# A change to a kernel

A Trainium2 kernel in raw Bass. Each change is traced through the code before it is run; then its result is given, and at the end why.

## The inputs

From the reference program:

~~~python
kernel_name = 'mk_macaron_d1_jaxref_r8_7ffc76'
~~~

The reference program's inputs, by name, type and shape:

~~~text
L0_attn_up_x: float32 [4, 1024, 128]
L0_attn_W_up: float32 [128, 256]
L0_attn_b_up: float32 [256]
L0_attn_conv_w: float32 [128, 3]
L0_attn_conv_b: float32 [128]
L0_attn_W_delta: float32 [128, 128]
L0_attn_b_delta: float32 [128]
L0_attn_W_B: float32 [128, 64]
L0_attn_b_B: float32 [64]
L0_attn_W_C: float32 [128, 64]
L0_attn_b_C: float32 [64]
L0_attn_A_log: float32 [128, 64]
L0_attn_D_skip: float32 [128]
L0_attn_W_down: float32 [128, 128]
L0_attn_b_down: float32 [128]
L0_ffn_gate_w: float32 [64, 128]
L0_ffn_gate_bias: float32 [64]
L0_ffn_Wg: float32 [64, 88, 128]
L0_ffn_Wu: float32 [64, 88, 128]
L0_ffn_Wd: float32 [64, 128, 88]
L0_ffn_Sg: float32 [176, 128]
L0_ffn_Su: float32 [176, 128]
L0_ffn_Sd: float32 [128, 176]
~~~

## The kernel

This version passes the check below. Parts that the changes do not touch are left out, as marked.

~~~python
from contextlib import ExitStack
import concourse.bass as bass
from concourse import mybir
F32 = mybir.dt.float32
F16 = mybir.dt.float16
ALU = mybir.AluOpType
ACT = mybir.ActivationFunctionType
AX_X = mybir.AxisListType.X
ds = bass.ds
P = 128
BATCH, SEQ = 4, 1024
TOKENS = BATCH * SEQ
BLK = 512
NBLK = TOKENS // BLK
HALVES = SEQ // BLK
SUB = BLK // P
HSLOTS = 4
HLAG = 3
# ... lines 19 to 27 stand in the diff
PER_GROUP = EXPERTS // GROUPS
ROUTED_ROWS = EXPERTS * INNER
ROWS = ROUTED_ROWS + SHARED
ROUTED_TILES = ROUTED_ROWS // P
TILES = -(-ROWS // P)
LAST = ROWS - (TILES - 1) * P
ROUTED_SCALE = 2.5
EPS = 1e-5
WS = 64.0
PAD = 1e30
GONE = -1e30
GPAD = GROUPS + KEEP_GROUPS
# ... lines 40 to 46 stand in the diff
            return ctx.enter_context(nc.sbuf_tensor(name, shape, dt))
        def sem(name):
            return ctx.enter_context(nc.semaphore(name))
        x = sb("x", [P, TOKENS])
# ... lines 51 to 57 stand in the diff
        F4 = sb("F4", [P, TOKENS])
        xh = F1[:, :].bitcast(F16)
        rwt = F2[:, :].bitcast(F16)
        delta = F1
        left, dx = F2, F2
        normed, conv_x = F3, F3
        gate = F4
        bs = sb("b_halves", [P, TOKENS], F16)
        cs = sb("c_halves", [P, TOKENS], F16)
        arena = sb("arena", [P, (4 + SLOTS) * SEQ])
        silu_g = [arena[:, k * BLK:(k + 1) * BLK] for k in range(2)]
        prod = [arena[:, (2 + k) * BLK:(3 + k) * BLK] for k in range(2)]
        hid = [arena[:, (4 + k) * BLK:(5 + k) * BLK] for k in range(2)]
        halves = arena[:, 6 * BLK:(6 + HSLOTS + TILES - ROUTED_TILES) * BLK].bitcast(F16)
# ... lines 72 to 92 stand in the diff
        cent, sq, xn = [cf[:, k * BLK:(k + 1) * BLK] for k in range(3)]
        sqs = [cf[:, k * BLK:(k + 1) * BLK] for k in range(2)]
        expo, score, choice, rest = [bf[:, k * NE:(k + 1) * NE] for k in range(4)]
# ... lines 96 to 111 stand in the diff
        s_aneg = sem("a_neg_ready")
        s_out = sem("out_stored")
        s_mean, s_cent, s_sq, s_var, s_rstd, s_rstd_ps, s_xn = map(sem, (
            "mean_ready", "centred", "squared", "var_ready", "rstd_ready", "rstd_spread", "normed"))
        m_mean, m_cent, m_sq, m_var, m_newton, m_rstd, m_rstd_ps, m_norm = map(sem, (
            "m_mean_ready", "m_centred", "m_squared", "m_var_ready", "m_newton_chain", "m_rstd_ready",
            "m_rstd_spread", "m_normed"))
        s_xhi, s_xlo = sem("x_high"), sem("x_low")
        s_logit, s_expo, s_rwp, s_rwt_ps, s_rwt = map(sem, (
            "logits_ready", "exp_ready", "routing_ready", "routing_transposed", "routing_stored"))
        s_vec = sem("vector_chain")
        s_g, s_u, s_rw, s_silu, s_prod, s_hid, s_hhi, s_hlo, s_dn, s_xadd = map(sem, (
            "gate_rows", "up_rows", "weight_rows", "silu_ready", "product_ready", "hidden_ready",
            "hidden_high", "hidden_low", "down_done", "x_updated"))
        s_l, s_r, s_lsb, s_gate, s_conv, s_x1, s_zd, s_zb, s_zc, s_abs, s_e, s_sp, s_rel, s_dl, s_dxs, \
            s_bh, s_ch, s_bl = map(sem, (
                "left_rows", "right_rows", "left_stored", "gate_stored", "conv_ready", "conv_x_ready",
                "delta_rows", "b_rows", "c_rows", "abs_ready", "exp_abs_ready", "log1p_ready", "relu_ready",
# ... lines 130 to 135 stand in the diff
        s_mix, s_xmix = sem("mixer_rows"), sem("x_mixed")
# ... lines 137 to 143 stand in the diff
        chunks = []
        for w, src, n in ((wg, wg_in, ROWS // 3), (wu, wu_in, ROWS // 3), (wd, wd_in, (TILES - 1) * P // 3)):
            for c in range(3):
                chunks.append((w, c * n, n, src[:, c * n:(c + 1) * n], P))
        chunks.append((wd, (TILES - 1) * P, P, wd_last, LAST))
        stage_of = [(F3, 0), (F3, 2048), (F4, 0), (F4, 2048)]
        def stage(c):
            buf, at = stage_of[c % 4]
# ... lines 152 to 175 stand in the diff
        def _(pe):
            for s in (s_dn, s_yacc, m_var):
                pe.sem_inc(s, CREDIT[s])
            def mm(dst, lhsT, rhs, start=True, stop=True):
                return pe.matmul(dst, lhsT, rhs, start=start, stop=stop)
            def column_of_rstd(t):
# ... lines 182 to 192 stand in the diff
                    for t in range(SUB):
                        i = mm(bank[:, 7, t * P:(t + 1) * P], column_of_rstd(t), eye[:, :])
                    i.then_inc(s_rstd_ps, 1)
                if place == AT_LOGITS:
                    pe.wait_ge(s_xn, r + 1)
                    for t in range(SUB):
                        i = mm(bank[:, 7, t * EXPERTS:(t + 1) * EXPERTS], xn[:, t * P:(t + 1) * P], gate_w_sb[:, :])
                    i.then_inc(s_logit, 1)
                if place == PREP:
# ... lines 202 to 214 stand in the diff
                    wh, wl = w[0][:, ds(j * P, P)], w[1][:, ds(j * P, P)]
                    mm(dst, wh, hi, True, False)
                    mm(dst, wh, lo, False, False)
                    return mm(dst, wl, hi, False, True)
                pe.wait_ge(s_silu, u + 1)
# ... lines 220 to 222 left out
            def down(j, u, slot, start=False, stop=False):
                pe.wait_ge(s_hlo, done(s_hlo, u))
                wh, wl = wd[0][:, ds(j * P, P)], wd[1][:, ds(j * P, P)]
                mm(bank[:, 6, :], wh, hid_hi[slot], start, False)
                mm(bank[:, 6, :], wh, hid_lo[slot], False, False)
# ... lines 228 to 233 stand in the diff
                base = layer * NBLK * TILES
                def tiles(blk, last=False):
                    u = base + blk * TILES
                    def step(q, j, k, start=False):
                        rows(blk, q + j, u + q + j, j % 2)
                        d = q + j - HLAG
                        if start:
                            pe.wait_ge(s_xadd, layer * NBLK + blk + 1)
# ... lines 242 to 254 left out
                    for k in range(HLAG):
                        if not last:
                            if k == 0:
                                weight_rows(blk + 1, layer * NBLK + blk + 1)
                                pe.wait_ge(s_xlo, done(s_xlo, layer * NBLK + blk + 1))
# ... lines 260 to 264 left out
                pe.wait_ge(s_xlo, done(s_xlo, layer * NBLK))
                for k in range(HLAG):
                    rows(0, k, base + k, k % 2)
                with pe.Fori(0, NBLK - 1) as blk:
                    tiles(blk)
                tiles(NBLK - 1, last=True)
            def mixer():
# ... lines 272 to 286 stand in the diff
                for n in range(NBLK):
                    pe.wait_ge(m_norm, n + 1)
                    for t in range(SUB):
                        i = mm(bank[:, 4 + n % 2, t * P:(t + 1) * P], column_of_rstd(n * SUB + t), eye[:, :])
                    i.then_inc(m_rstd_ps, 1)
                pe.wait_ge(m_norm, done(m_norm, NBLK - 1))
                with pe.Fori(0, BATCH) as b:
                    for h in range(HALVES):
                        n = b * HALVES + h
                        src = normed[:, ds(b * SEQ + h * BLK, BLK)]
                        pe.wait_ge(s_lsb, n + 1)
                        mm(bank[:, h, :], w_up_sb[:, 0:P], src).then_inc(s_l, 1)
                        pe.wait_ge(s_gate, n + 1)
                        mm(bank[:, 2 + h, :], w_up_sb[:, P:2 * P], src).then_inc(s_r, 1)
                pe.wait_ge(s_lsb, done(s_lsb, NBLK - 1))
                pe.wait_ge(s_gate, done(s_gate, NBLK - 1))
                with pe.Fori(0, BATCH) as b:
                    for h in range(HALVES):
                        n = b * HALVES + h
# ... lines 306 to 358 stand in the diff
                        pe.wait_ge(s_xmix, b * HALVES + h + 1)
                        mm(bank[:, h, :], w_down_sb[:, :], gate[:, ds(b * SEQ + h * BLK, BLK)]).then_inc(s_mix, 1)
            pe.wait_ge(s_x, 64)
            pe.wait_ge(s_small, SMALL)
            pe.wait_ge(s_const, NCONST)
            ffn(0)
            pe.wait_ge(s_xadd, NBLK + 1)
            mixer()
            pe.wait_ge(s_xmix, 2 + NBLK)
            ffn(1)
        @block.scalar
        def _(act):
            for s in (s_silu, s_lsb, s_gate, s_rel, s_crow, s_x1):
                act.sem_inc(s, CREDIT[s])
            def prepare(place, blk, r):
                if place == AT_SQUARE:
                    act.wait_ge(s_cent, r + 1)
                    act.activation(sq, cent, ACT.Square).then_inc(s_sq, 1)
                if place == AT_TANH:
                    act.wait_ge(s_xn, r + 1)
                    act.activation(xh[:, ds(blk * BLK, BLK)], xn, ACT.Copy).then_inc(s_xhi, 1)
                    act.wait_ge(s_logit, r + 1)
                    act.activation(expo, bank[:, 7, 0:NE], ACT.Tanh, scale=0.5).then_inc(s_expo, 1)
# ... lines 382 to 385 left out
            def silu(u, k):
                act.wait_ge(s_g, u + 1)
                act.wait_ge(s_prod, u + 1)
                act.activation(silu_g[k], bank[:, k, :], ACT.Silu, scale=1.0 / WS).then_inc(s_silu, 1)
            def high(u, k, slot):
                act.wait_ge(s_hid, done(s_hid, u))
                act.wait_ge(s_dn, u + 1)
                act.activation(hid_hi[slot], hid[k], ACT.Copy).then_inc(s_hhi, 1)
            def ffn(layer):
# ... lines 395 to 397 left out
                if layer == 0:
                    for c, (w, at, n, src, rows) in enumerate(chunks):
                        act.wait_ge(s_stage[c % 4], 16 * (c // 4 + 1))
                        act.activation(w[0][0:rows, at:at + n], stage(c), ACT.Copy, scale=WS).then_inc(s_whi, 1)
                base = layer * NBLK * TILES
# ... lines 403 to 423 left out
            def mixer():
                with act.Fori(0, NBLK // 2) as n:
                    for k in range(2):
                        act.wait_ge(m_cent, done(m_cent, 2 * n + k))
                        act.wait_ge(m_var, 2 * n + k + 1)
                        act.activation(sqs[k], normed[:, ds((2 * n + k) * BLK, BLK)], ACT.Square).then_inc(m_sq, 1)
                act.wait_ge(s_pad, 1)
                with act.Fori(0, BATCH) as b:
                    for h in range(HALVES):
                        n = b * HALVES + h
                        act.wait_ge(s_l, n + 1)
                        act.activation(left[:, ds(b * (SEQ + TAPS - 1) + TAPS - 1 + h * BLK, BLK)], bank[:, h, :],
                                       ACT.Identity, bias=vecs[:, V_UPL:V_UPL + 1]).then_inc(s_lsb, 1)
                    for h in range(HALVES):
                        n = b * HALVES + h
                        act.wait_ge(s_r, n + 1)
# ... lines 440 to 446 stand in the diff
                with act.Fori(0, BATCH) as b:
                    for h in range(HALVES):
                        n = b * HALVES + h
                        bias = vecs[:, V_DELTA:V_DELTA + 1]
                        at = b * SEQ + h * BLK
                        act.wait_ge(s_zd, n + 1)
                        act.wait_ge(s_dl, n + 1)
                        act.activation(decay[0][:, 0:BLK], bank[:, h, :], ACT.Abs, bias=bias).then_inc(s_abs, 1)
                        act.wait_ge(s_abs, n + 1)
                        act.activation(decay[0][:, 0:BLK], decay[0][:, 0:BLK], ACT.Exp, scale=-1.0).then_inc(s_e, 1)
                        act.wait_ge(s_e, n + 1)
                        act.activation(decay[0][:, 0:BLK], decay[0][:, 0:BLK], ACT.Ln, bias=1.0).then_inc(s_sp, 1)
                        act.activation(decay[1][:, 0:BLK], bank[:, h, :], ACT.Relu, bias=bias).then_inc(s_rel, 1)
                        act.wait_ge(s_zb, n + 1)
                        act.activation(bs[:, ds(at, BLK)], bank[:, 2 + h, :], ACT.Identity,
                                       bias=vecs[:, V_B:V_B + 1]).then_inc(s_bh, 1)
                        act.wait_ge(s_zc, n + 1)
                        act.activation(cs[:, ds(at, BLK)], bank[:, 4 + h, :], ACT.Identity,
# ... lines 465 to 483 stand in the diff
            mixer()
            ffn(1)
        @block.vector
        def _(dve):
            for s in (s_vec, m_cent, m_norm, s_prod, s_hid, s_xadd, s_bl, s_dl, s_scan, s_skip, s_xmix):
# ... lines 489 to 502 left out
            def prepare(place, blk, r):
                if place == AT_CENT:
                    dve.wait_ge(s_mean, r + 1)
                    dve.tensor_tensor(cent, x[:, ds(blk * BLK, BLK)], bank[:, 7, :], ALU.subtract).then_inc(s_cent, 1)
                if place == AT_NORM:
                    dve.wait_ge(s_rstd_ps, r + 1)
                    dve.wait_ge(s_xlo, r + 1)
                    dve.tensor_tensor(xn, cent, bank[:, 7, :], ALU.mult).then_inc(s_xn, 1)
                for first, count, at, places in ((0, NEWTON_STEPS, AT_NEWTON, AT_SPREAD - AT_NEWTON),
                                                 (NEWTON_STEPS, ROUTE_STEPS, AT_ROUTE, PREP - AT_ROUTE)):
                    if at <= place < at + places:
                        lo = first + count * (place - at) // places
                        hi = first + count * (place - at + 1) // places
                        chain(r, lo, hi)
            def chain(r, lo, hi):
# ... lines 518 to 529 left out
                def tt(o, a, b, op):
                    chained(lambda: dve.tensor_tensor(o, a, b, op))
# ... lines 532 to 542 left out
                cg = choice.rearrange("p (g e) -> p g e", g=NG)
# ... lines 544 to 549 left out
                for w in (2, 1):
                    tt(n2[:, :, 0:w], h4[:, :, 0:w], h4[:, :, w:2 * w], ALU.min)
                    tt(m2[:, :, 0:w], l4[:, :, 0:w], l4[:, :, w:2 * w], ALU.max)
                    tt(h4[:, :, 0:w], h4[:, :, 0:w], h4[:, :, w:2 * w], ALU.max)
                    tt(l4[:, :, 0:w], n2[:, :, 0:w], m2[:, :, 0:w], ALU.max)
                tt(gscore[:, :, 0:GROUPS], h4[:, :, 0].rearrange("p (t g) -> p t g", t=SUB),
# ... lines 556 to 564 stand in the diff
                tt(rest, rest, choice, ALU.not_equal)
                tt(score, score, rest, ALU.mult)
                chained(lambda: dve.tensor_reduce(denom[:, :], s3, AX_X, ALU.add))
                chained(lambda: dve.tensor_scalar(denom[:, :], denom[:, :], 1e-20, 1.0 / (ROUTED_SCALE * WS),
                                                  ALU.add, ALU.mult))
# ... lines 570 to 574 left out
                for last, ready in ((NEWTON_STEPS, s_rstd), (CHAIN, s_rwp)):
                    if lo < last <= hi:
                        dve.wait_ge(s_vec, r * CHAIN + last + 1)
                        dve.sem_inc(ready, 1)
            def hidden(u, k, block=None, routed=True):
                dve.wait_ge(s_silu, done(s_silu, u))
# ... lines 581 to 583 left out
                dve.wait_ge(s_prod, done(s_prod, u))
                dve.wait_ge(s_hlo, u + 1)
                if block is not None:
                    dve.wait_ge(s_rw, block + 1)
                if routed:
                    dve.tensor_tensor(hid[k], prod[k], bank[:, 4, :], ALU.mult).then_inc(s_hid, 1)
                else:
                    dve.tensor_scalar(hid[k], prod[k], WS, None, ALU.mult).then_inc(s_hid, 1)
            def ffn(layer):
                for place in range(PREP + 1):
                    prepare(place, 0, layer * NBLK)
                if layer == 0:
                    for c, (w, at, n, src, rows) in enumerate(chunks):
                        dve.wait_ge(s_whi, c + 1)
                        dve.scalar_tensor_tensor(w[1][0:rows, at:at + n], stage(c), WS, w[0][0:rows, at:at + n],
                                                 ALU.mult, ALU.subtract).then_inc(s_split, 1)
                base = layer * NBLK * TILES
                def tiles(blk, last=False):
# ... lines 602 to 614 left out
                    dve.wait_ge(s_dn, done(s_dn, u + TILES - 1))
                    xb = x[:, ds(blk * BLK, BLK)]
                    dve.scalar_tensor_tensor(xb, bank[:, 6, :], 0.5 / (WS * WS), xb, ALU.mult, ALU.add)\
                        .then_inc(s_xadd, 1)
# ... lines 619 to 623 left out
            def mixer():
                lp = left[:, :].rearrange("p (b t) -> p b t", b=BATCH)
                dve.memset(lp[:, :, 0:TAPS - 1], 0.0).then_inc(s_pad, 1)
                with dve.Fori(0, NBLK // 2) as n:
                    for k in range(2):
                        at = ds((2 * n + k) * BLK, BLK)
                        dve.wait_ge(m_mean, 2 * n + k + 1)
                        dve.tensor_tensor(normed[:, at], x[:, at], bank[:, k, :], ALU.subtract).then_inc(m_cent, 1)
# ... lines 632 to 636 left out
                dve.wait_ge(m_var, done(m_var, NBLK - 1))
                newton(chained, bank[:, 2, 0:NBLK * SUB], NBLK * SUB)
                dve.sem_inc(m_rstd, 1)
                for n in range(NBLK):
                    at = slice(n * BLK, (n + 1) * BLK)
                    dve.wait_ge(m_rstd_ps, n + 1)
                    dve.tensor_tensor(normed[:, at], normed[:, at], bank[:, 4 + n % 2, :], ALU.mult).then_inc(m_norm, 1)
                dve.wait_ge(s_pad, 1)
                with dve.Fori(0, BATCH) as b:
# ... lines 646 to 657 stand in the diff
                    for h in range(HALVES):
                        n = b * HALVES + h
                        at = b * SEQ + h * BLK
                        dve.wait_ge(s_rel, done(s_rel, n))
                        dve.tensor_tensor(delta[:, ds(at, BLK)], decay[0][:, 0:BLK], decay[1][:, 0:BLK], ALU.add)\
                            .then_inc(s_dl, 1)
                        dve.wait_ge(s_dl, done(s_dl, n))
                        dve.tensor_tensor(dx[:, ds(at, BLK)], delta[:, ds(at, BLK)], conv_x[:, ds(at, BLK)], ALU.mult)\
                            .then_inc(s_dxs, 1)
                        low = slice(STATE, P)
                        for dst, hi_done, bk, v in ((bs, s_bh, 2, V_B), (cs, s_ch, 4, V_C)):
                            part = dst[low, ds(at, BLK)]
# ... lines 670 to 711 stand in the diff
                        dve.wait_ge(s_mix, n + 1)
                        dve.scalar_tensor_tensor(xb, bank[:, h, :], vecs[:, V_DOWN:V_DOWN + 1], xb, ALU.add, ALU.add)\
                            .then_inc(s_xmix, 1)
            dve.wait_ge(s_x, 64)
            dve.wait_ge(s_small, SMALL)
            dve.wait_ge(s_const, NCONST)
            ffn(0)
            mixer()
            ffn(1)
        @block.gpsimd
        def _(pool):
            pool.sem_inc(s_xlo, CREDIT[s_xlo])
            pool.sem_inc(s_hlo, CREDIT[s_hlo])
            pool.sem_inc(s_term, CREDIT[s_term])
            pool.memset(mean_w[:, :], 1.0 / P).then_inc(s_const, 1)
            pool.memset(gscore[:, :, GROUPS:], PAD).then_inc(s_const, 1)
# ... lines 728 to 731 left out
            def ffn(layer):
# ... lines 733 to 736 left out
                base = layer * NBLK * TILES
# ... lines 738 to 751 left out
                    for j in range(ROUTED_TILES, TILES):
                        low(u + j, j % 2, HSLOTS + j - ROUTED_TILES)
                prepare(0, layer * NBLK)
                with pool.Fori(0, NBLK - 1) as blk:
# ... lines 756 to 767 stand in the diff
    import numpy as np
    import concourse.bacc as bacc
    from concourse.bass_utils import run_bass_kernel_spmd as run
    a = {k.split("_", 2)[2]: np.asarray(v) for k, v in inputs.items()}
    pairs = INNER // 2
    rows = lambda w: w.reshape(EXPERTS, pairs, 2, P).transpose(1, 0, 2, 3).reshape(-1, P)
    h = P
    col = lambda v: v.reshape(P, 1)
    twice = lambda v: np.concatenate([v, v], axis=-1)
# ... lines 777 to 783 stand in the diff
        "w_delta": a["W_delta"],
        "w_b2": twice(a["W_B"]),
        "w_c2": twice(a["W_C"]),
        "w_down": a["W_down"],
# ... lines 788 to 794 stand in the diff
        "wu_in": np.concatenate([rows(a["Wu"]), a["Su"]], axis=0).T,
# ... lines 796 to 802 stand in the diff
    arrays = {k: np.ascontiguousarray(v) for k, v in arrays.items()}
    nc = bacc.Bacc("TRN2", target_bir_lowering=False, num_devices=1)
    args = [nc.dram_tensor(k, v.shape, mybir.dt.from_np(v.dtype), kind="ExternalInput").ap()
            for k, v in arrays.items()]
# ... lines 807 to 810 left out
~~~

## The check

Each version is built for the chip and then run in the instruction-level simulator with its race detector on. The run must end, and the outputs must be finite and agree with the reference within bounds. A version can fail by a data race, a semaphore race, a deadlock, NaN or inf, wrong values, a read of memory that it has not written, or a refusal by the build. The simulator fills memory that was never written with NaN and refuses most reads of bytes that still belong to an earlier tile.

## Change 1, to the kernel above

~~~diff
--- before.py
+++ after.py
@@ -19,9 +19,12 @@
 PREP = 20
 MAGIC = 0x5F3759DF
 NEWTON = 3
+STATE = 64
+CH = P // 2
+PAIRS = STATE // 2
+SCANS = 2 * PAIRS
 SLOTS = 4
 YLAG = 3
-STATE = 64
 TAPS = 3
 EXPERTS, INNER, SHARED = 64, 88, 176
 GROUPS, KEEP_GROUPS, TOPK = 8, 4, 8
@@ -40,7 +43,7 @@
 V_UPL, V_UPR, V_TAP, V_CONV, V_DELTA, V_B, V_C, V_SKIP, V_DOWN = 0, 1, 2, 5, 6, 7, 8, 9, 10
 NVEC = 11
 def macaron(nc, x_in, w_up, w_delta, w_b2, w_c2, w_down, vecs_in, a_log, gate_wt, gate_bias,
-            wg_in, wu_in, wd_in, wd_last, row_of_expert_in, one_hot_in, eye_in, eye16_in, out):
+            wg_in, wu_in, wd_in, wd_last, row_of_expert_in, states_in, fold_in, eye_in, eye16_in, out):
     ctx = ExitStack()
     with ctx:
         def sb(name, shape, dt=F32):
@@ -51,7 +54,7 @@
         wg = [sb(f"wg_{k}", [P, TILES * P], F16) for k in ("high", "low")]
         wu = [sb(f"wu_{k}", [P, TILES * P], F16) for k in ("high", "low")]
         wd = [sb(f"wd_{k}", [P, TILES * P], F16) for k in ("high", "low")]
-        row_of_expert = sb("row_of_expert", [P, P], F16)
+        upper = [[x[:, (2 * k + i) * SEQ:(2 * k + i + 1) * SEQ] for i in range(2)] for k in range(2)]
         F1 = sb("F1", [P, TOKENS])
         F2 = sb("F2", [P, BATCH * (SEQ + TAPS - 1)])
         F3 = sb("F3", [P, TOKENS])
@@ -72,21 +75,19 @@
         hid_hi = [halves[:, 2 * k * BLK:(2 * k + 1) * BLK] for k in range(HSLOTS + TILES - ROUTED_TILES)]
         hid_lo = [halves[:, (2 * k + 1) * BLK:(2 * k + 2) * BLK] for k in range(HSLOTS + TILES - ROUTED_TILES)]
         decay = [arena[:, k * SEQ:(k + 1) * SEQ] for k in range(2)]
-        state = [arena[:, (2 + k) * SEQ:(3 + k) * SEQ] for k in range(2)]
-        term = [arena[:, (4 + k) * SEQ:(5 + k) * SEQ] for k in range(SLOTS)]
-        w_up_sb = sb("w_up_sb", [P, 2 * P])
-        w_delta_sb = sb("w_delta_sb", [P, P])
-        w_b_sb = sb("w_b_sb", [P, P])
-        w_c_sb = sb("w_c_sb", [P, P])
+        c_row = [arena[:, (2 + k) * SEQ:(3 + k) * SEQ] for k in range(2)]
+        state = [arena[:, (4 + k) * SEQ:(5 + k) * SEQ] for k in range(SLOTS)]
+        w_up_sb, w_delta_sb, w_b_sb, w_c_sb = [state[-1][:, lo * P:hi * P] for lo, hi in ((0, 2), (2, 3), (3, 4), (4, 5))]
         w_down_sb = sb("w_down_sb", [P, P])
         vecs = sb("vecs", [P, NVEC])
         a_neg = sb("a_neg", [P, STATE])
         gate_w_sb = sb("gate_w_sb", [P, EXPERTS])
         gate_b_sb = sb("gate_b_sb", [P, EXPERTS])
-        one_hot = sb("one_hot", [P, STATE], F16)
+        states_sb = sb("states_sb", [P, STATE * CH], F16)
+        fold = sb("fold", [P, 3 * CH])
         eye = sb("eye", [P, P])
-        eye16 = sb("eye16", [P, P], F16)
-        mean_w = sb("mean_w", [P, P])
+        eye16, row_of_expert = [state[2][:, k * P // 2:(k + 1) * P // 2].bitcast(F16) for k in range(2)]
+        mean_w = sb("mean_w", [P, 1])
         NE = SUB * EXPERTS
         NG = SUB * GROUPS
         cf, bf = cs[:, :].bitcast(F32), bs[:, :].bitcast(F32)
@@ -96,16 +97,18 @@
         hi4, lo4 = [bf[:, (4 * NE + k * NG * 4):(4 * NE + (k + 1) * NG * 4)] for k in range(2)]
         mn, ml = [bf[:, (5 * NE + k * NG * 2):(5 * NE + (k + 1) * NG * 2)] for k in range(2)]
         rwp = bs[:, 12 * NE:14 * NE].rearrange("p (t e) -> p t e", t=SUB)
-        top8 = sb("top8", [P, 2, SUB, 8])
+        top8, gleft, gmask = [bf[:, 7 * NE + a:7 * NE + b] for a, b in ((0, 16 * SUB), (16 * SUB, 28 * SUB), (28 * SUB, 36 * SUB))]
+        top8 = top8.rearrange("p (k t e) -> p k t e", k=2, t=SUB)
+        gleft = gleft.rearrange("p (t g) -> p t g", t=SUB)
         gscore = sb("gscore", [P, SUB, GPAD])
-        gleft = sb("gleft", [P, SUB, GPAD])
-        gmask = sb("gmask", [P, NG])
         denom = sb("denom", [P, SUB])
         nt = NBLK * SUB
-        var_t, tmp_t, rstd_t = [sb(f"rstd_{k}", [P, nt]) for k in range(3)]
+        var_t, tmp_t, rstd_t = [bf[:, 7 * NE + 36 * SUB + k * nt:7 * NE + 36 * SUB + (k + 1) * nt] for k in range(3)]
         bank = ctx.enter_context(nc.psum_tensor("bank", [P, 8, BLK], F32))
         s_x = sem("x_loaded")
         s_small = sem("small_loaded")
+        s_states = sem("states_loaded")
+        s_again = sem("tables_loaded_again")
         s_stage = [sem(f"stage_loaded{k}") for k in range(4)]
         s_split = sem("weights_split")
         s_const = sem("constants_set")
@@ -130,6 +133,7 @@
                 "delta_ready", "dx_ready", "b_high", "c_high", "bc_low"))
         s_taps = sem("conv_chain")
         s_pad = sem("left_padded")
+        s_rep, s_back = sem("replicated"), sem("x_back")
         s_bps, s_cps, s_dec, s_crow, s_dbx, s_scan, s_term, s_yacc, s_skip, s_gated = map(sem, (
             "b_spread", "c_spread", "decay_ready", "c_copied", "dbx_ready", "scan_done", "term_ready",
             "term_added", "y_skip", "gated_ready"))
@@ -137,7 +141,7 @@
         s_pass = sem("passed")
         s_whi = sem("weight_highs_made")
         CREDIT = {s_cent: 1, s_silu: 2, s_prod: 2, s_hid: 2, s_hlo: 2, s_dn: HSLOTS, s_xadd: 1, s_xlo: 1,
-                  s_lsb: 2, s_gate: 2, s_rel: 2, s_bl: 4, s_dl: 1, s_scan: 2, s_crow: 1, s_term: 2,
+                  s_lsb: 2, s_gate: 2, s_rel: 2, s_bl: 4, s_dl: 1, s_scan: 2, s_crow: 1, s_term: 4,
                   s_yacc: SLOTS, s_skip: 1, s_xmix: 2, s_x1: 1, s_vec: 1, m_cent: 2, m_var: 2, m_norm: 2}
         def done(s, i):
             return CREDIT[s] + i + 1
@@ -152,24 +156,51 @@
             return buf[0:chunks[c][4], at:at + chunks[c][2]]
         AT_MEAN, AT_CENT, AT_SQUARE, AT_VAR, AT_NEWTON, AT_SPREAD, AT_NORM, AT_LOGITS, AT_TANH, AT_ROUTE = \
             0, 1, 1, 2, 3, 6, 7, 8, 8, 9
+        REP = 16 * 6
         block = ctx.enter_context(nc.Block())
         @block.sync
         def _(sp):
             for k in range(4):
                 w = TOKENS // 4
                 sp.dma_start(x[:, k * w:(k + 1) * w], x_in[:, k * w:(k + 1) * w]).then_inc(s_x, 16)
-            for dst, src in ((gate_w_sb, gate_wt), (gate_b_sb, gate_bias), (eye16, eye16_in), (vecs, vecs_in),
-                             (a_neg, a_log), (w_up_sb, w_up), (w_delta_sb, w_delta), (w_b_sb, w_b2),
-                             (w_c_sb, w_c2), (w_down_sb, w_down), (one_hot, one_hot_in), (eye, eye_in), (row_of_expert, row_of_expert_in)):
-                sp.dma_start(dst[:, :], src).then_inc(s_small, 16)
+            for dst, src in ((gate_w_sb[:, :], gate_wt), (gate_b_sb[:, :], gate_bias), (eye16, eye16_in),
+                             (eye[:, :], eye_in), (row_of_expert, row_of_expert_in), (vecs[:, :], vecs_in),
+                             (a_neg[:, :], a_log), (fold[:, :], fold_in), (w_down_sb[:, :], w_down),
+                             (w_up_sb, w_up), (w_delta_sb, w_delta), (w_b_sb, w_b2), (w_c_sb, w_c2)):
+                sp.dma_start(dst, src).then_inc(s_small, 16)
             for c, (w, at, n, src, rows) in enumerate(chunks):
                 if c >= 4:
                     sp.wait_ge(s_split, c - 4 + 1)
                 sp.dma_start(stage(c), src).then_inc(s_stage[c % 4], 16)
-            with sp.Fori(0, NBLK) as blk:
-                sp.wait_ge(s_xadd, done(s_xadd, NBLK + blk))
-                sp.dma_start(out[:, ds(blk * BLK, BLK)], x[:, ds(blk * BLK, BLK)]).then_inc(s_out, 16)
+            sp.dma_start(states_sb[:, :], states_in).then_inc(s_states, 16)
+            def store(layer):
+                with sp.Fori(0, NBLK) as blk:
+                    sp.wait_ge(s_xadd, done(s_xadd, layer * NBLK + blk))
+                    sp.dma_start(out[:, ds(blk * BLK, BLK)], x[:, ds(blk * BLK, BLK)]).then_inc(s_out, 16)
+            store(0)
             sp.wait_ge(s_out, 16 * NBLK)
+            up, lo, hi = slice(CH, P), slice(0, CH), slice(CH, P)
+            for b in range(BATCH):
+                at = slice(b * SEQ, (b + 1) * SEQ)
+                sp.wait_ge(s_dxs, HALVES * (b + 1))
+                if b >= 2:
+                    sp.wait_ge(s_scan, done(s_scan, (b - 1) * SCANS - 1))
+                for src, dst in zip((delta, dx), upper[b % 2]):
+                    sp.dma_start(dst[lo, :], src[up, at]).then_inc(s_rep, 16)
+                    sp.dma_start(dst[hi, :], src[up, at]).then_inc(s_rep, 16)
+                sp.wait_ge(s_rep, REP * b + 16 * 4)
+                for src in (delta, dx):
+                    sp.dma_start(src[hi, at], src[0:CH, at]).then_inc(s_rep, 16)
+            for k in range(2):
+                if k == 1:
+                    sp.wait_ge(s_yacc, done(s_yacc, BATCH * SCANS - 2))
+                    for dst, src in ((eye16, eye16_in), (row_of_expert, row_of_expert_in)):
+                        sp.dma_start(dst, src).then_inc(s_again, 16)
+                sp.wait_ge(s_scan, done(s_scan, (BATCH - 1 + k) * SCANS - 1))
+                part = slice(k * TOKENS // 2, (k + 1) * TOKENS // 2)
+                sp.dma_start(x[:, part], out[:, part]).then_inc(s_back, 16)
+            store(1)
+            sp.wait_ge(s_out, 2 * 16 * NBLK)
         SMALL = 16 * 13
         NCONST = 8
         @block.tensor
@@ -182,11 +213,11 @@
                 return rstd_t[:, t:t + 1].broadcast_to([P, P])
             def prepare(place, blk, r):
                 if place == AT_MEAN:
-                    mm(bank[:, 7, :], mean_w[:, :], x[:, ds(blk * BLK, BLK)]).then_inc(s_mean, 1)
+                    mm(bank[:, 7, :], mean_w[:, :].broadcast_to([P, P]), x[:, ds(blk * BLK, BLK)]).then_inc(s_mean, 1)
                 if place == AT_VAR:
                     pe.wait_ge(s_sq, r + 1)
                     for t in range(SUB):
-                        i = mm(bank[:, 7, t:t + 1], sq[:, t * P:(t + 1) * P], mean_w[:, 0:1])
+                        i = mm(bank[:, 7, t:t + 1], sq[:, t * P:(t + 1) * P], mean_w[:, :])
                     i.then_inc(s_var, 1)
                 if place == AT_SPREAD:
                     pe.wait_ge(s_rstd, r + 1)
@@ -202,13 +233,13 @@
                     pe.wait_ge(s_rwp, r + 1)
                     dst = bank[:, 7, 0:BLK // 2].bitcast(F16)
                     for t in range(SUB):
-                        i = pe.transpose(dst[:, t * P:(t + 1) * P], rwp[:, t, :], eye16[:, :])
+                        i = pe.transpose(dst[:, t * P:(t + 1) * P], rwp[:, t, :], eye16)
                     i.then_inc(s_rwt_ps, 1)
             def weight_rows(blk, n):
                 pe.wait_ge(s_rwt, n + 1)
                 if not (isinstance(n, int) and n == 0):
                     pe.wait_ge(s_hid, done(s_hid, n * TILES - (TILES - ROUTED_TILES) - 1))
-                mm(bank[:, 4, :], row_of_expert[:, :], rwt[:, ds(blk * BLK, BLK)]).then_inc(s_rw, 1)
+                mm(bank[:, 4, :], row_of_expert, rwt[:, ds(blk * BLK, BLK)]).then_inc(s_rw, 1)
             def rows(blk, j, u, k):
                 hi, lo = xh[:, ds(blk * BLK, BLK)], xh[:, ds(blk * BLK + TOKENS, BLK)]
                 def product(dst, w):
@@ -228,6 +259,8 @@
                 mm(bank[:, 6, :], wl, hid_hi[slot], False, stop).then_inc(s_dn, 1)
             def ffn(layer):
                 for place in range(PREP + 1):
+                    if layer == 1 and place == PREP:
+                        pe.wait_ge(s_again, 16 * 2)
                     prepare(place, 0, layer * NBLK)
                 if layer == 0:
                     pe.wait_ge(s_split, len(chunks))
@@ -272,15 +305,15 @@
                 def variance(n, k):
                     pe.wait_ge(m_sq, n + 1)
                     for t in range(SUB):
-                        i = mm(bank[:, 2, ds(n * SUB + t, 1)], sqs[k][:, t * P:(t + 1) * P], mean_w[:, 0:1])
+                        i = mm(bank[:, 2, ds(n * SUB + t, 1)], sqs[k][:, t * P:(t + 1) * P], mean_w[:, :])
                     i.then_inc(m_var, 1)
                 for k in range(2):
-                    mm(bank[:, k, :], mean_w[:, :], x[:, k * BLK:(k + 1) * BLK]).then_inc(m_mean, 1)
+                    mm(bank[:, k, :], mean_w[:, :].broadcast_to([P, P]), x[:, k * BLK:(k + 1) * BLK]).then_inc(m_mean, 1)
                 with pe.Fori(0, NBLK // 2 - 1) as n:
                     for k in range(2):
                         variance(2 * n + k, k)
                         pe.wait_ge(m_cent, 2 * n + k + 3)
-                        mm(bank[:, k, :], mean_w[:, :], x[:, ds((2 * n + k + 2) * BLK, BLK)]).then_inc(m_mean, 1)
+                        mm(bank[:, k, :], mean_w[:, :].broadcast_to([P, P]), x[:, ds((2 * n + k + 2) * BLK, BLK)]).then_inc(m_mean, 1)
                 for k in range(2):
                     variance(NBLK - 2 + k, k)
                 pe.wait_ge(m_rstd, 1)
@@ -306,53 +339,53 @@
                         src = conv_x[:, ds(b * SEQ + h * BLK, BLK)]
                         pe.wait_ge(s_x1, done(s_x1, b))
                         pe.wait_ge(s_rel, n + 1)
-                        mm(bank[:, h, :], w_delta_sb[:, :], src).then_inc(s_zd, 1)
+                        mm(bank[:, h, :], w_delta_sb, src).then_inc(s_zd, 1)
                         pe.wait_ge(s_bl, 2 * n + 1)
-                        mm(bank[:, 2 + h, :], w_b_sb[:, :], src).then_inc(s_zb, 1)
+                        mm(bank[:, 2 + h, :], w_b_sb, src).then_inc(s_zb, 1)
                         pe.wait_ge(s_bl, 2 * n + 2)
-                        mm(bank[:, 4 + h, :], w_c_sb[:, :], src).then_inc(s_zc, 1)
+                        mm(bank[:, 4 + h, :], w_c_sb, src).then_inc(s_zc, 1)
                 pe.wait_ge(s_bl, done(s_bl, 2 * NBLK - 1))
                 pe.wait_ge(s_rel, done(s_rel, NBLK - 1))
-                def pair(b, n, adds):
-                    halves = [(h, *add) for add in adds for h in range(HALVES)]
-                    def add_half():
-                        if not halves:
-                            return
-                        h, base, j, start, stop = halves.pop(0)
-                        if h == 0:
-                            if start:
-                                pe.wait_ge(s_skip, b + 1)
-                            pe.wait_ge(s_term, done(s_term, base + j))
-                        i = mm(bank[:, 6 + h, :], eye[:, :], term[j % SLOTS][:, h * BLK:(h + 1) * BLK], start, stop)
+                def add(u, k, b=None, stop=False):
+                    if b is not None:
+                        pe.wait_ge(s_skip, b + 1)
+                    pe.wait_ge(s_term, done(s_term, u))
+                    to_y = fold[:, CH:] if k % 2 == 0 else fold[:, 0:P]
+                    for h in range(HALVES):
+                        i = mm(bank[:, 6 + h, :], to_y, state[k][:, h * BLK:(h + 1) * BLK], b is not None, stop)
                         if h == HALVES - 1:
                             i.then_inc(s_yacc, 1)
-                    if n is None:
-                        while halves:
-                            add_half()
-                        return
-                    for stack, first, freed, ready in ((bs, 0, s_scan, s_bps), (cs, 4, s_crow, s_cps)):
+                        yield
+                def spread(b, p, stack, first, ready):
+                    sel = states_sb[:, ds(2 * CH * p, 2 * CH)]
+                    for h in range(HALVES):
+                        i = mm(bank[:, first + h, :], sel, stack[:, ds(b * SEQ + h * BLK, BLK)])
+                    i.then_inc(ready, 1)
+                def pair(b, p, k, adds):
+                    n = b * PAIRS + p
+                    halves = [step for one in adds for step in (one,) * HALVES]
+                    pe.wait_ge(s_scan, 2 * n + 1)
+                    spread(b, p, bs, 2 * k, s_bps)
+                    for one in halves[:2]:
+                        next(one)
+                    pe.wait_ge(s_crow, n + 1)
+                    spread(b, p, cs, 4, s_cps)
+                    for one in halves[2:]:
+                        next(one)
+                pe.wait_ge(s_states, 16)
+                for b in range(BATCH):
+                    u = b * SCANS
+                    over = [] if b == 0 else [add(u - YLAG + k, (SLOTS - YLAG + k) % SLOTS, stop=(k == YLAG - 1))
+                                              for k in range(YLAG)]
+                    pair(b, 0, 0, over[:2])
+                    pair(b, 1, 1, over[2:] + [add(u, 0, b)])
+                    with pe.Fori(1, PAIRS // 2) as q:
                         for k in range(2):
-                            at = n[0] + n[1] + k
-                            sel = one_hot[:, ds(at, 1)].broadcast_to([P, P])
-                            pe.wait_ge(freed, b * STATE + at + 1)
-                            for h in range(HALVES):
-                                to = first + h + (2 * k if stack is bs else 0)
-                                i = mm(bank[:, to, :], sel, stack[:, ds(b * SEQ + h * BLK, BLK)])
-                            i.then_inc(ready, 1)
-                            for _ in range({(0, 0): 1, (0, 1): 0, (4, 0): 2, (4, 1): 1}[first, k]):
-                                add_half()
-                def states(b, first=False):
-                    u = b * STATE
-                    over = [] if first else [(u - STATE, STATE - YLAG + k, False, k == YLAG - 1) for k in range(YLAG)]
-                    pair(b, (0, 0), over[:2])
-                    pair(b, (0, 2), over[2:] + [(u, 0, True, False)])
-                    with pe.Fori(1, STATE // SLOTS) as q:
-                        for k in range(0, SLOTS, 2):
-                            pair(b, (SLOTS * q, k), [(u + SLOTS * q, k - YLAG + j, False, False) for j in range(2)])
-                states(0, first=True)
-                with pe.Fori(1, BATCH) as b:
-                    states(b)
-                pair(BATCH, None, [((BATCH - 1) * STATE, STATE - YLAG + k, False, k == YLAG - 1) for k in range(YLAG)])
+                            pair(b, 2 * q + k, k, [add(u + SLOTS * q + 2 * k - YLAG + j, (2 * k - YLAG + j) % SLOTS)
+                                                   for j in range(2)])
+                for k in range(YLAG):
+                    for _ in add(BATCH * SCANS - YLAG + k, (SLOTS - YLAG + k) % SLOTS, stop=(k == YLAG - 1)):
+                        pass
                 with pe.Fori(0, BATCH) as b:
                     for h in range(HALVES):
                         pe.wait_ge(s_gated, b + 1)
@@ -440,7 +473,7 @@
                         act.activation(gate[:, ds(b * SEQ + h * BLK, BLK)], bank[:, 2 + h, :], ACT.Silu,
                                        bias=vecs[:, V_UPR:V_UPR + 1]).then_inc(s_gate, 1)
                     act.wait_ge(s_conv, b + 1)
-                    act.activation(conv_x[:, ds(b * SEQ, SEQ)], state[0], ACT.Silu,
+                    act.activation(conv_x[:, ds(b * SEQ, SEQ)], state[2], ACT.Silu,
                                    bias=vecs[:, V_CONV:V_CONV + 1]).then_inc(s_x1, 1)
                 act.preload_act_table_set("natural_log_exp_and_others")
                 act.activation(a_neg[:, :], a_neg[:, :], ACT.Exp).then_inc(s_aneg, 1)
@@ -465,19 +498,20 @@
                                        bias=vecs[:, V_C:V_C + 1]).then_inc(s_ch, 1)
                 act.wait_ge(s_aneg, 2)
                 act.wait_ge(s_dl, 1 + NBLK)
-                with act.Fori(0, BATCH) as b:
-                    with act.Fori(0, STATE // SLOTS) as q:
-                        for k0 in range(0, SLOTS, 2):
-                            for k in (k0, k0 + 1):
-                                act.wait_ge(s_scan, b * STATE + SLOTS * q + k + 1)
-                                act.activation(decay[k % 2], delta[:, ds(b * SEQ, SEQ)], ACT.Exp,
-                                               scale=a_neg[:, ds(SLOTS * q + k, 1)]).then_inc(s_dec, 1)
-                            for k in (k0, k0 + 1):
-                                u = b * STATE + SLOTS * q + k
-                                act.wait_ge(s_cps, u + 1)
-                                act.wait_ge(s_yacc, u + 1)
-                                act.activation(term[k].rearrange("p (h t) -> p h t", h=HALVES), bank[:, 4:6, :],
-                                               ACT.Copy).then_inc(s_crow, 1)
+                for b in range(BATCH):
+                    parts = (delta[:, b * SEQ:(b + 1) * SEQ], upper[b % 2][0])
+                    act.wait_ge(s_rep, REP * (b + 1))
+                    with act.Fori(0, PAIRS // 2) as q:
+                        for k in range(2):
+                            n = b * PAIRS + 2 * q + k
+                            for c in range(2):
+                                act.wait_ge(s_scan, 2 * n + c + 1)
+                                act.activation(decay[c], parts[c], ACT.Exp,
+                                               scale=a_neg[:, ds(c * PAIRS + 2 * q + k, 1)]).then_inc(s_dec, 1)
+                            act.wait_ge(s_cps, n + 1)
+                            act.wait_ge(s_term, 2 * n + 2)
+                            act.activation(c_row[k].rearrange("p (h t) -> p h t", h=HALVES), bank[:, 4:6, :],
+                                           ACT.Copy).then_inc(s_crow, 1)
             act.wait_ge(s_small, SMALL)
             act.wait_ge(s_const, NCONST)
             ffn(0)
@@ -556,9 +590,9 @@
                    l4[:, :, 0].rearrange("p (t g) -> p t g", t=SUB), ALU.add)
                 each(lambda t: dve.max(top8[:, 0, t, :], gscore[:, t, :]))
                 each(lambda t: dve.match_replace(gleft[:, t, :], top8[:, 0, t, :], gscore[:, t, :], GONE))
-                tt(gmask[:, :].rearrange("p (t g) -> p t g", t=SUB), gscore[:, :, 0:GROUPS],
+                tt(gmask.rearrange("p (t g) -> p t g", t=SUB), gscore[:, :, 0:GROUPS],
                    gleft[:, :, 0:GROUPS], ALU.not_equal)
-                tt(cg, cg, gmask[:, :].unsqueeze(2).broadcast_to([P, NG, PER_GROUP]), ALU.mult)
+                tt(cg, cg, gmask.unsqueeze(2).broadcast_to([P, NG, PER_GROUP]), ALU.mult)
                 at = [slice(t * EXPERTS, (t + 1) * EXPERTS) for t in range(SUB)]
                 each(lambda t: dve.max(top8[:, 1, t, :], choice[:, at[t]]))
                 each(lambda t: dve.match_replace(rest[:, at[t]], top8[:, 1, t, :], choice[:, at[t]], GONE))
@@ -646,12 +680,12 @@
                     tap = [left[:, ds(b * (SEQ + TAPS - 1) + k, SEQ)] for k in range(TAPS)]
                     w = [vecs[:, V_TAP + k:V_TAP + k + 1] for k in range(TAPS)]
                     dve.wait_ge(s_lsb, done(s_lsb, b * HALVES + HALVES - 1))
-                    dve.tensor_scalar(term[0], tap[0], w[0], None, ALU.mult).then_inc(s_taps, 1)
+                    dve.tensor_scalar(state[0], tap[0], w[0], None, ALU.mult).then_inc(s_taps, 1)
                     dve.wait_ge(s_taps, 2 * b + 1)
-                    dve.scalar_tensor_tensor(term[1], tap[1], w[1], term[0], ALU.mult, ALU.add).then_inc(s_taps, 1)
+                    dve.scalar_tensor_tensor(state[1], tap[1], w[1], state[0], ALU.mult, ALU.add).then_inc(s_taps, 1)
                     dve.wait_ge(s_taps, 2 * b + 2)
                     dve.wait_ge(s_x1, b + 1)
-                    dve.scalar_tensor_tensor(state[0], tap[2], w[2], term[1], ALU.mult, ALU.add).then_inc(s_conv, 1)
+                    dve.scalar_tensor_tensor(state[2], tap[2], w[2], state[1], ALU.mult, ALU.add).then_inc(s_conv, 1)
                 dve.wait_ge(s_aneg, 1)
                 dve.tensor_scalar(a_neg[:, :], a_neg[:, :], -1.0, None, ALU.mult).then_inc(s_aneg, 1)
                 with dve.Fori(0, BATCH) as b:
@@ -670,42 +704,44 @@
                             dve.wait_ge(hi_done, n + 1)
                             dve.scalar_tensor_tensor(part, bank[low, bk + h, :], vecs[low, v:v + 1], part,
                                                      ALU.add, ALU.subtract).then_inc(s_bl, 1)
-                dve.wait_ge(s_dxs, NBLK)
                 def split(ap):
                     return ap.rearrange("p (h t) -> p h t", h=HALVES)
-                def pair(b, n):
-                    for k in range(2):
-                        dbx = bank[:, 2 * k:2 * k + 2, :]
-                        dve.wait_ge(s_bps, b * STATE + n + k + 1)
-                        dve.tensor_tensor(dbx, dbx, split(dx[:, ds(b * SEQ, SEQ)]), ALU.mult).then_inc(s_dbx, 1)
-                    for k in range(2):
-                        u = b * STATE + n + k
+                def pair(b, p, k):
+                    n = b * PAIRS + p
+                    parts = (dx[:, b * SEQ:(b + 1) * SEQ], upper[b % 2][1])
+                    pairs_b = bank[:, 2 * k:2 * k + 2, :]
+                    dbx = (bank[:, 2 - 2 * k:4 - 2 * k, :], pairs_b)
+                    dve.wait_ge(s_bps, n + 1)
+                    for c in range(2):
+                        dve.tensor_tensor(dbx[c], pairs_b, split(parts[c]), ALU.mult).then_inc(s_dbx, 1)
+                    for c in range(2):
+                        u = 2 * n + c
                         dve.wait_ge(s_dbx, u + 1)
                         dve.wait_ge(s_dec, u + 1)
-                        dve.wait_ge(s_term, u + 1)
-                        dve.tensor_tensor_scan(state[k], decay[k],
-                                               bank[:, 2 * k:2 * k + 2, :].rearrange("p h t -> p (h t)"),
+                        dve.wait_ge(s_yacc, u + 1)
+                        dve.tensor_tensor_scan(state[2 * k + c], decay[c], dbx[c].rearrange("p h t -> p (h t)"),
                                                0.0, ALU.mult, ALU.add).then_inc(s_scan, 1)
                 def finish(b):
                     at = b * SEQ
-                    dve.wait_ge(s_yacc, done(s_yacc, b * STATE + STATE - 1))
+                    dve.wait_ge(s_yacc, done(s_yacc, b * SCANS + SCANS - 1))
                     dve.scalar_tensor_tensor(split(delta[:, ds(at, SEQ)]), split(conv_x[:, ds(at, SEQ)]),
                                              vecs[:, V_SKIP:V_SKIP + 1], bank[:, 6:8, :], ALU.mult, ALU.add)\
                         .then_inc(s_skip, 1)
                     dve.wait_ge(s_skip, done(s_skip, b))
                     dve.tensor_tensor(gate[:, ds(at, SEQ)], gate[:, ds(at, SEQ)], delta[:, ds(at, SEQ)], ALU.mult)\
                         .then_inc(s_gated, 1)
-                def states(b, first=False):
-                    pair(b, 0)
-                    if not first:
+                for b in range(BATCH):
+                    dve.wait_ge(s_rep, REP * (b + 1))
+                    for k in range(2):
+                        pair(b, k, k)
+                    if b > 0:
                         finish(b - 1)
-                    with dve.Fori(1, STATE // 2) as p:
-                        pair(b, 2 * p)
-                states(0, first=True)
-                with dve.Fori(1, BATCH) as b:
-                    states(b)
+                    with dve.Fori(1, PAIRS // 2) as q:
+                        for k in range(2):
+                            pair(b, 2 * q + k, k)
                 finish(BATCH - 1)
                 with dve.Fori(0, BATCH) as b:
+                    dve.wait_ge(s_back, 8 * b + 16)
                     for h in range(HALVES):
                         n = b * HALVES + h
                         xb = x[:, ds(b * SEQ + h * BLK, BLK)]
@@ -756,12 +792,12 @@
                     tiles(blk)
                 tiles(NBLK - 1, last=True)
             ffn(0)
-            with pool.Fori(0, BATCH * STATE // SLOTS) as q:
+            with pool.Fori(0, BATCH * SCANS // SLOTS) as q:
                 for k in range(SLOTS):
                     u = SLOTS * q + k
+                    pool.wait_ge(s_crow, done(s_crow, 2 * q + k // 2))
                     pool.wait_ge(s_scan, done(s_scan, u))
-                    pool.wait_ge(s_crow, done(s_crow, u))
-                    pool.tensor_tensor(term[k], state[k % 2], term[k], ALU.mult).then_inc(s_term, 1)
+                    pool.tensor_tensor(state[k], state[k], c_row[k // 2], ALU.mult).then_inc(s_term, 1)
             ffn(1)
 _OUT = (P, TOKENS)
 def kernel(**inputs):
@@ -777,7 +813,7 @@
     wd_rows = np.concatenate([rows(a["Wd"].transpose(0, 2, 1)), a["Sd"].T], axis=0)
     full = (TILES - 1) * P
     row_of_expert = np.repeat(np.eye(EXPERTS, dtype=np.float16), 2, axis=1)
-    one_hot = np.eye(STATE, dtype=np.float16)
+    states = np.repeat(np.eye(STATE, dtype=np.float16), CH, axis=1)
     arrays = {
         "x_in": a["up_x"].reshape(TOKENS, P).T,
         "w_up": a["W_up"],
@@ -788,7 +824,7 @@
         "vecs_in": np.concatenate([col(a["b_up"][:P]), col(a["b_up"][P:]), a["conv_w"], col(a["conv_b"]),
                                    col(a["b_delta"]), col(twice(a["b_B"])), col(twice(a["b_C"])),
                                    col(a["D_skip"]), col(a["b_down"])], axis=1),
-        "a_log": a["A_log"],
+        "a_log": a["A_log"].reshape(2, CH, PAIRS, 2).transpose(3, 1, 0, 2).reshape(P, STATE),
         "gate_wt": a["gate_w"].T,
         "gate_bias": np.broadcast_to(a["gate_bias"], (P, EXPERTS)),
         "wg_in": np.concatenate([rows(a["Wg"]), a["Sg"]], axis=0).T,
@@ -796,7 +832,9 @@
         "wd_in": wd_rows[:full].reshape(TILES - 1, P, h).transpose(1, 0, 2).reshape(P, full),
         "wd_last": wd_rows[full:],
         "row_of_expert_in": np.concatenate([row_of_expert, row_of_expert], axis=0),
-        "one_hot_in": np.concatenate([one_hot, one_hot], axis=0),
+        "states_in": np.concatenate([states, states], axis=0),
+        "fold_in": np.concatenate([np.zeros((P, CH)), np.tile(np.eye(CH), (2, 1)), np.zeros((P, CH))],
+                                  axis=1).astype(np.float32),
         "eye_in": np.eye(P, dtype=np.float32),
         "eye16_in": np.eye(P, dtype=np.float16),
     }
~~~

### Trace

1. The diff in order.
   - Constants: `CH`=64, `PAIRS`=32, `SCANS`=64 are added.
   - Arguments: `states_in`, `fold_in` replace `one_hot_in`.
   - SBUF: `upper` aliases `x`; `c_row` and `state` re-cut the arena; projection weights move to `state[3]`; `eye16` and `row_of_expert` to `state[2]`; `mean_w` shrinks to [P,1]; `top8`, `gleft`, `gmask` and the rstd tiles move into `bf`.
   - Semaphores: `s_states`, `s_again`, `s_rep`, `s_back` are new; the `s_term` credit becomes 4.
   - Sync: `x` is stored after ffn(0), halves are replicated, `x` and the tables are reloaded, `x` is stored again.
   - PE: `fold` adds, spreads to banks 0-5, a wait on `s_again`.
   - ACT: `conv_x` is read from `state[2]`; two decays and one C copy per pair.
   - DVE: conv temporaries, paired dbx and scans, a wait on `s_back`.
   - Pool: product in place in `state[k]`. Host: `a_log`, `states`, `fold`.

2. Space, in bytes per partition. `x` 16384, six weights of 46*128*2 = 70656, F1 16384, F2 16416, F3 and F4 32768, `bs` and `cs` 16384, arena 32768: 201760. Small tiles: `w_down_sb` 512, `vecs` 44, `a_neg`, `gate_w_sb`, `gate_b_sb` 768, `states_sb` 8192, `fold` 768, `eye` 512, `mean_w` 4, `gscore` 192, `denom` 16: 11008. The total is 212768 against about 208 KiB. Rounding 44, 4 and 16 up to 32-byte units adds 64, giving 212832. It fits.

3. Do the aliases collide? In `bf`, `top8` starts at 7*256=1792; 144 columns plus 3*32 end at 2032 of 2048. `rwp` ends at 1792. In the arena, `halves` spans 3072 to 6144; `state[2]` starts at 6144 and `state[3]` at 7168. The tables therefore survive ffn(0). The projections finish before `state[3]` is first scanned: PE reaches its first spread after them, and DVE waits for `s_bps`. These close.

4. Is the state mapping right? `a_log` puts state parity and channel on the partition, and channel half and pair in the column, matching `c * PAIRS + p`. The selector columns for pair p are 64 copies of state 2p, then 64 of 2p+1. `fold[:, CH:]` is 128 wide and sums into partitions 0-63; `fold[:, 0:P]` sums into 64-127. Even `state` slots hold c=0. The values agree.

5. Do the paired banks race? Pair 0 spreads B to banks 0-1; dbx 0 goes to 2-3, dbx 1 stays in 0-1. Pair 1 writes 2-3 only at `s_scan` 3, credit 2 plus scan 0, so the reader of 2-3 is done. Its dbx 0 enters banks 0-1 behind scan 1 on VectorE, which the Trainium skill calls strict FIFO. Pair 2 waits for 5, thus for scan 2, the reader of that dbx. Middle pair n=16 waits for 33 and the last pair n=127 for 255, always past scan 2n-2. C copies at banks 4-5 wait behind `s_crow`.

6. Can the scan ring stall? Scan u waits for `s_yacc` u+1 with credit 4: u=4 needs one add, which PE issues in pair 1. The C copy of pair 2 waits for `s_term` 6, four credits plus two products. Pool waits for `s_crow` 1+2q+k//2+1 and for the scan. At a batch end the three `over` adds come in pairs 0 and 1 of the next batch, and `finish` follows DVE's first two pairs. Scan 3 of the next batch needs the old last slot-3 add, which pair 1 issues right after its B spread, with no dependence on `finish`. The ring advances.

7. Is `x` safe as `upper`? Sync waits for `s_out` 128 before the first copy, and `s_dxs` 2 puts it after the mixer's reads of `x`. Batch 2 waits for all scans of batch 0, each of which followed its own decay and dbx reads. Upper rows of `delta` and `dx` are overwritten after `s_rep` 96b+64, when the four reads of them are complete. Consumers wait for 96(b+1). The table reload waits for `s_yacc` 4+254+1, past the last use of `state[2]`, and PE waits for `s_again` 32. All closed.

8. The return of `x`. The only increments of the new `s_back` are in `for k in range(2)`: `sp.dma_start(x[:, part], out[:, part]).then_inc(s_back, 16)`. The whole sync block is printed, and unchanged omitted lines cannot name a new semaphore. `CREDIT` has no `s_back`. Its ceiling is 32.

9. DVE waits in `with dve.Fori(0, BATCH) as b: dve.wait_ge(s_back, 8 * b + 16)`. The trips give b=0: 16, b=1: 24, b=2: 32, b=3: 40. Could anything supply the last 8? The DMA count is fixed at two and `store` raises `s_out`, so nothing does. At b=3 DVE stops before its updates of blocks 6 and 7. `s_xmix` falls short, PE halts at `pe.wait_ge(s_xmix, 2 + NBLK)`, and sync waits in `store(1)` for an `s_xadd` that never comes.

10. Could a different fault arrive earlier? The wait for 16 at b=0 shares its semaphore with both reload DMAs, and the second is issued without waiting for the first. The Trainium skill warns that increments of two DMAs in flight can mix on one semaphore. In practice the first reload is issued after batch 2's scans and has all of batch 3 to land before the second starts, so the mixing is possible in principle rather than bound to occur. A strict detector might report it.

11. Ranking: the wait for 40 against a ceiling of 32 fails on every schedule. The shared count of step 10 is a weaker rival. Space, banks, aliases and values closed. The forecast is a hang in the mixer's final loop, at its fourth trip.

Verdict before the run: it deadlocks (chance of passing: 3 in 100).

### Result

The version failed with a semaphore race.

~~~text
SemaphoreRace: Activation (I-3713) waits for semaphore $165 replicated >= 96, which can be met by SP (I-105) (incremented it to 16), SP (I-106) (incremented it to 32), SP (I-107) (incremented it to 48), SP (I-108) (incremented it to 64), SP (I-110) (incremented it to 80), SP (I-111) (incremented it to 96) and also by SP (I-105) (incremented it to 16), SP (I-106) (incremented it to 32), SP (I-107) (incremented it to 48), SP (I-108) (incremented it to 64), SP (I-110) (incremented it to 80), SP (I-111) (incremented it to 96), SP (I-113) (incremented it to 112), SP (I-114) (incremented it to 128), SP (I-115) (incremented it to 144), SP (I-116) (incremented it to 160), SP (I-119) (incremented it to 192): on hardware the wait may pass after either.
~~~

## Trying a fix

The message names the Activation wait for 96 on the semaphore that the `s_rep` arithmetic matches. SP I-105 to I-108 and I-110, I-111 are batch 0's four upper copies and two row overwrites, six increments of 16. Batch 1's copies, I-113 to I-116, and I-119 raise it further. The added loop waits only for `REP * b + 16 * 4`, then issues the overwrites and passes to the next batch after `s_dxs`, which says nothing of their landing. Their missing increments can be filled by batch 1. VectorE's wait and SP's own wait for 160 have the same gap. SP must see each batch's full count before issuing more; there one wait serves every consumer. `s_back` repeats the slip for 16, and asks for 24, 32 and 40 against a ceiling of 32.

~~~diff
--- before.py
+++ after.py
@@ -192,4 +192,5 @@
                 for src in (delta, dx):
                     sp.dma_start(src[hi, at], src[0:CH, at]).then_inc(s_rep, 16)
+                sp.wait_ge(s_rep, REP * (b + 1))
             for k in range(2):
                 if k == 1:
@@ -742,5 +743,5 @@
                 finish(BATCH - 1)
                 with dve.Fori(0, BATCH) as b:
-                    dve.wait_ge(s_back, 8 * b + 16)
+                    dve.wait_ge(s_back, 16 * 2)
                     for h in range(HALVES):
                         n = b * HALVES + h
~~~

Each later `s_rep` increment now follows SP's wait for all 96 of the batch before, so no count can be mixed. The new wait depends only on DMAs already issued, so it adds no cycle. Both `x` reloads total 32, and VectorE takes exactly that count, which removes step 9's deadlock and step 10's mixing. No space is added. A fault hidden in the paired scans or in the omitted lines remains the main risk, though the printed mapping and ring agree. Chance of passing: 80 in 100.

The patched version failed with a data race.

~~~text
RaceCondition: Single-core race (core 0)
WRITE(bank) without proper synchronization with prior op READ(bank) which is DVE instruction #1256, but this WRITE is only synchronized with DVE instructions through #1255.
Prior Instruction I-5459 : DVE TensorScalarPtr wait:S[term_added]>=2 out=[dt.float32@arena_set+5120:[[8192, 128], [1, 1024]]] in=[dt.float32@arena_set+1024:[[8192, 128], [1, 1024]], 0, dt.float32@bank_set:[[4096, 128], [1, 1024]]] op0=AluOpType.mult reverse0=False op1=AluOpType.add reverse1=False apply_transpose=False is_tensor_scalar_addr=False is_scalar_tensor_tensor=True is_tensor_tensor_scan=True negate_second_output=False  update:S[scan_done]++1
[cut]
~~~

### A second try, on top of the first

The first fault is gone: the run ended on a bank race that it hid. I-5459, DVE #1256, waits for `s_yacc` 2, reads `decay[1]` and banks 0-1 and writes `state[1]`: it is scan 1. The writer's line is cut. PE's pair 1 spread waits for `s_scan` 3, credit 2 plus scan 0, and writes banks 2-3. VectorE's next product, pair 1's `dbx[0]`, writes banks 0-1. Through `s_bps` it knows only of scan 0, #1255, so it is the likely writer. Step 5's queue order is not accepted as completion. The changed `dbx` placement set this off. Pair n needs scan 2n-1 finished: `s_scan` 2+2n. Within a pair, `dbx[1]` likewise overwrites `pairs_b` behind the unawaited read for `dbx[0]`, so it gets a wait for `s_dbx` 2n+1.

~~~diff
--- before.py
+++ after.py
@@ -714,5 +714,8 @@
                     dbx = (bank[:, 2 - 2 * k:4 - 2 * k, :], pairs_b)
                     dve.wait_ge(s_bps, n + 1)
+                    dve.wait_ge(s_scan, 2 * n + 2)
                     for c in range(2):
+                        if c == 1:
+                            dve.wait_ge(s_dbx, 2 * n + 1)
                         dve.tensor_tensor(dbx[c], pairs_b, split(parts[c]), ALU.mult).then_inc(s_dbx, 1)
                     for c in range(2):
~~~

At n=0 the credit of 2 satisfies the new `s_scan` wait. Later it asks only for scans already issued on VectorE, and the `s_dbx` wait asks for the product just issued, so neither adds a cycle. Together they order every bank overwrite in `pair` behind VectorE's reads. PE, Activation and Pool already wait across their reuses. No space or count changes. A later hidden race or an error in the values remains possible. Chance of passing: 77 in 100.

The patched version passed the check.

The passing run confirms the combined patch in simulation; it was not run on a chip. Try 1 errs on "SP's own wait for 160": exactly 96 + 64 = 160 has been issued there. "SP must see each batch's full count" is one cure; separate semaphores also would serve. The patch cures both faults but gives up overlap between batches' copies, and between the last reload and the first updates of `x`. The `s_dbx` wait is unproven alone. The writer of the second race is inferred, since its line is cut: PE's next write to banks 0-1 waits for `s_scan` 5, which covers scan 1, so the product of pair 1 is the write that fits.

## Why change 1 failed

The rule for `s_rep` comes from the Trainium skill's DMA page: each DMA posts up to 16 separate increments, so two in flight on one semaphore can fill each other's count. A later increment is harmless if it is ordered after the wait or after the increments that the wait counted. Batch 1's copies were ordered after neither. Before the change nothing was replicated by DMA.

The second run adds a rule for the banks: an overwrite needs a wait, or between two VectorE instructions a wait or an explicit drain, that covers the last read, and queue order on VectorE is neither. Before the change each product stayed in its own banks, and PE refilled them only after `freed` reported the scan that had read them; VectorE's wait for the spread carried that order. Placing `dbx[0]` in the other pair's banks lost it.

A chip could be harmed by the first fault: `src[hi, at]` of `delta` or `dx` may still hold its old channels when Exp or the product reads it, giving wrong values (not run).

The trace in hindsight. Step 7 went wrong. It wrote "Consumers wait for 96(b+1)." and ended with "All closed." It assumed that 96 could come only from batch 0's six DMAs. Sync's waits at 64 and 160 are exact totals of what has been issued; the consumers' wait at 96 is not.

Step 10 saw this very hazard on `s_back`, but played it down as needing slow timing and did not carry it back to `s_rep`. An unordered increment counts however much time usually passes.

Steps 8 and 9 hold by arithmetic: b=3 waits for 40 against a ceiling of 32, a hang that would come later (not run). In the patched version VectorE waits for 32, the total of both reloads, so neither the hang nor the mixing remains.

Step 5 used FIFO order to close the overwrite of the banks that scan 2n-1 reads. The second run's race names scan 1 as the uncovered read. Queue order alone is not completion, and the Trainium skill's VectorE page says that an instruction not held starts earlier. The run passed once `pair` waited for that scan and for the first product. Step 11 took this over when it counted the banks as closed, and it ranked the shared count below a hang that the run never reached.

To carry over. When DMAs of successive rounds share a semaphore, check for every waiter, not only the issuing engine, that a later round's DMA is ordered after that wait or after all the increments it counts. Ask this before checking whether the totals are reachable. When a result moves to another buffer, look for a wait that covers that buffer's last read, even on the same engine.
